# A change to a kernel

A Trainium2 kernel in raw Bass. Each change is traced through the code before it is run; then its result is given, and at the end why.

## The inputs

From the reference program:

~~~python
kernel_name = 'mk_decoder_postln_d1_seqx_r4_1b0175'
~~~

The reference program's inputs, by name, type and shape:

~~~text
x: float32 [8, 256, 512]
ctx_2048: float32 [8, 256, 512]
L0_attn_w_qkv: float32 [1536, 512]
L0_attn_w_proj: float32 [512, 512]
L0_xattn_ssm_kernel: float32 [32, 512]
L0_xattn_D: float32 [32]
L0_ffn_router_w: float32 [8, 512]
L0_ffn_wg: float32 [8, 512, 352]
L0_ffn_wu: float32 [8, 512, 352]
L0_ffn_wd: float32 [8, 352, 512]
L0_ffn_sg: float32 [512, 704]
L0_ffn_su: float32 [512, 704]
L0_ffn_sd: float32 [704, 512]
~~~

## The kernel

This version passes the check below. Parts that the changes do not touch are left out, as marked.

~~~python
from contextlib import ExitStack
import concourse.bass as bass
from concourse import mybir
STAGE = 3
F32 = mybir.dt.float32
F32R = mybir.dt.float32r
BF16 = mybir.dt.bfloat16
I32 = mybir.dt.int32
ALU = mybir.AluOpType
ACT = mybir.ActivationFunctionType
X = mybir.AxisListType.X
ds = bass.ds
P = 128
MAGIC = 12582912.0
MASKED = -1.0e30
LN_EPS = 1e-05
def build(nc, A):
    B, N, C = A["x"].shape
    H, DH = 16, C // 16
    TB = N // P
    NT = B * TB
    KC = C // P
# ... lines 23 to 28 left out
    WCH = 4
# ... lines 30 to 33 left out
    I = N // HK
    E, _, F = A["wg"].shape
    J = 2 * P
    JT = J // P
    RJOBS = (2 * NT * P + E * (J - 1)) // J
# ... lines 39 to 41 left out
    out_tok = A["out"].rearrange("b (t p) c -> p (b t) c", p=P)
    wqkv_v = A["w_qkv"].rearrange("(t p) c -> p t c", p=P)
    xg = nc.dram_tensor("xg", (RJOBS, J, C), F32, kind="Internal").ap()
    yg = nc.dram_tensor("yg", (RJOBS, J, C), F32, kind="Internal").ap()
    xg_rows = xg.rearrange("r j c -> (r j) c")
    yg_rows = yg.rearrange("r j c -> (r j) c")
    wproj_v = A["w_proj"].rearrange("(t p) c -> p t c", p=P)
    with ExitStack() as ctx:
        where = [(nc.sbuf_base + 31) // 32 * 32]
        def sb(name, shape, dt=F32):
            size = 4 if dt in (F32, F32R, I32) else 2
            for n in shape[1:]:
                size *= n
            size = (size + 31) // 32 * 32
            where[0] += size
            assert where[0] <= nc.sbuf_usable_end, (name, where[0])
            return nc.alloc_sbuf_tensor_at(name, shape, dt, offset=where[0] - size)
        def sem(name):
            return ctx.enter_context(nc.semaphore(name))
        xs = sb("xs", [P, NT, C])
        ident = sb("ident", [P, P])
# ... lines 63 to 67 left out
        mhalf = sb("mhalf", [P, NT])
        psum = ctx.enter_context(nc.psum_tensor("psum", [P, 8, 512], F32))
# ... lines 70 to 106 left out
        stats = sb("stats", [P, TB, 6])
# ... lines 108 to 118 left out
        after_a = where[0]
        wraw = sb("wraw", [P, WALL, C])
        wtern = sb("wtern", [P, WALL, C], BF16)
        where[0] = after_a
# ... lines 123 to 166 left out
        s_out = sem("s_out")
# ... lines 168 to 176 left out
        def _(sp):
# ... lines 178 to 199 left out
        def _(pool):
# ... lines 201 to 231 left out
            def low_parts(b):
                for k in range(OG // 2):
                    pool.wait_ge(hi_ready, OG // 2 * b + k + 1)
                    part = slice(2 * k, 2 * k + 2)
# ... lines 236 to 241 left out
        def _(act):
# ... lines 243 to 293 left out
        def _(dve):
# ... lines 295 to 315 left out
            for i in range(WALL // WCH):
                part = slice(i * WCH, (i + 1) * WCH)
# ... lines 318 to 336 left out
                step(b, "scale", nc.vector.tensor_scalar(qs[:], qs_r[:], 127.0, None, ALU.mult))
# ... lines 338 to 356 left out
            def residual(b):
                for t in range(TB):
                    dve.wait_ge(proj_ps, TB * b + t + 1)
                    row = xs[:, ds(TB * b + t, 1), :].rearrange("p a c -> p (a c)")
# ... lines 361 to 365 left out
                ins.then_inc(own_sem["stats"], 1)
                dve.wait_ge(own_sem["stats"], b + 1)
            def variance(b):
# ... lines 369 to 371 left out
                nc.vector.tensor_scalar(ve[:], mv[:, :, 1], LN_EPS, None, ALU.add).then_inc(var_ready, 1)
            def normalise(b):
# ... lines 374 to 378 left out
                for t in range(TB):
                    row = xs[:, ds(TB * b + t, 1), :].rearrange("p a c -> p (a c)")
                    ins = nc.vector.tensor_scalar(row, resid[:, t, :], mv[:, t, 0:1], rstd[:, t:t + 1], ALU.subtract, ALU.mult)
                ins.then_inc(x1_done, 1)
            def attention_rows(b):
# ... lines 384 to 404 left out
                nc.vector.tensor_scalar(aq[:], attn[:], MAGIC, 127.0, ALU.subtract, ALU.min).then_inc(aq_ready, 1)
# ... lines 406 to 427 left out
        def _(pe):
            mm = nc.tensor.matmul
            pe.wait_ge(s_wsum, 1)
            mm(psum[:, 0, 0:2], ones[:], wtot[:], start=True, stop=True).then_inc(s_wtot_ps, 1)
# ... lines 432 to 559 left out
        where[0] = mark_b
# ... lines 561 to 578 left out
        where[0] = max(end_b, end_a)
# ... lines 580 to 602 left out
        with nc.Block() as block:
            @block.sync
            def _(sp):
# ... lines 606 to 615 left out
                if STAGE == 2:
                    sp.wait_ge(x2_done, 1)
                    sp.dma_start(out_tok, xs[:]).then_inc(s_out, 16)
                    sp.wait_ge(s_out, 16)
            @block.gpsimd
            def _(pool):
# ... lines 622 to 630 left out
                def low_part(h, e, first):
                    pool.wait_ge(kvh_ready, h + 1)
                    if not first:
                        pool.wait_ge(y_ps, h - 1)
                    nc.gpsimd.tensor_tensor(kvl[e][:].rearrange("p k n -> p (k n)"), kv[e][:].rearrange("p a n -> p (a n)"),
                                            kvh[e][:].rearrange("p k n -> p (k n)").bitcast(F32), ALU.subtract).then_inc(kvl_ready, 1)
# ... lines 637 to 649 left out
            def _(act):
                for u in range(NT):
                    b, hc = u // 2, u % 2
                    act.wait_ge(cT_ps, u + 1)
                    nc.scalar.activation(cT[:, :, b, hc * P:(hc + 1) * P], psum[:, (2 * u) % 8, :].rearrange("p (k n) -> p k n", n=P),
                                         ACT.Copy).then_inc(cT_done, 1)
                act.wait_ge(cT_done, NT)
                def squares(h, e, first):
# ... lines 658 to 660 left out
                    nc.scalar.activation(kv[e][:, :, 0:I], a[:, :, ds(I * h, I)], ACT.Square).then_inc(kv_sq, 1)
                def high_part(h, e, first):
                    act.wait_ge(kv_sq, h + 1)
                    act.wait_ge(kv_ready, h + 1)
                    if not first:
                        act.wait_ge(y_ps, h - 1)
                    nc.scalar.activation(kvh[e][:].rearrange("p k n -> p (k n)"), kv[e][:].rearrange("p a n -> p (a n)"),
                                         ACT.Copy).then_inc(kvh_ready, 1)
# ... lines 669 to 679 left out
                nc.scalar.activation(g2[:], lnv2[:], ACT.Exp, scale=-0.5).then_inc(g2_ready, 1)
            @block.vector
            def _(dve):
# ... lines 683 to 692 left out
                def scale_by_q(h, e, first):
# ... lines 694 to 698 left out
                    for s in range(I):
                        ys = y[:, :, :, off[s]:off[s] + I - s]
                        last = (I - s - 1) * (I + 1) + 1
# ... lines 702 to 717 left out
                for u in range(NT):
                    dve.wait_ge(yT_ps, u + 1)
                    nc.vector.tensor_tensor(xs[:, u, :], xs[:, u, :], conv_out_bank(u), ALU.add).then_inc(res2, 1)
# ... lines 721 to 724 left out
                nc.vector.bn_stats(stats2[:, NT - 1, :], xs[:, NT - 1, :]).then_inc(own2, 1)
# ... lines 726 to 730 left out
                nc.vector.tensor_scalar(ve2[:], mv2[:, :, 1], LN_EPS, None, ALU.add).then_inc(own2, 1)
# ... lines 732 to 736 left out
                nc.vector.tensor_scalar(n1[:], n2[:], -0.5, 1.5, ALU.mult, ALU.add).then_inc(own2, 1)
# ... lines 738 to 744 left out
            def _(pe):
                mm = nc.tensor.matmul
# ... lines 747 to 786 left out
        UNITS = E + A["sg"].shape[1] // F
        assert UNITS == E + 2
        FT = [(f, min(P, F - f)) for f in range(0, F, P)]
# ... lines 790 to 811 stand in the diff
        keys = sb("keys", [P, NT, E])
        rest = sb("rest", [P, NT, E])
        one1 = sb("one1", [P, NT, E])
        one2 = sb("one2", [P, NT, E])
        both = sb("both", [P, NT, E])
        slots = sb("slots", [P, NT, E])
        before_t = sb("before_t", [P, NT, E])
        count = sb("count", [P, E])
        jobs_e = sb("jobs_e", [P, E])
        end_e = sb("end_e", [P, E])
# ... lines 822 to 849 stand in the diff
        rt_ready = sem("rt_ready")
        lg_ps = sem("lg_ps")
# ... lines 852 to 858 left out
        s_stg = [sem("s_stg_g"), sem("s_stg_u"), sem("s_stg_d")]
        s_row = [sem("s_row0"), sem("s_row1")]
# ... lines 861 to 868 stand in the diff
        hh_ready = sem("hh_ready")
        hl_ready = sem("hl_ready")
        dn_ps = sem("dn_ps")
# ... lines 872 to 907 stand in the diff
                return [(slice(0, P), slice(0, F // P)), (slice(0, F % P), slice(F // P, NF))]
# ... lines 909 to 971 stand in the diff
                pool.wait_ge(slot_ready, 1)
                for t in range(NT):
                    for w in range(2):
# ... lines 975 to 1033 stand in the diff
                def link(ins):
                    chain3[0] += 1
                    ins.then_inc(own3, 1)
                    dve.wait_ge(own3, chain3[0])
# ... lines 1038 to 1059 stand in the diff
                    link(tr(tot, ex[:], X, ALU.add))
                    link(nc.vector.reciprocal(rtot, tot))
                    link(tt(gates[:], ex[:], over(rtot), ALU.mult))
# ... lines 1063 to 1074 left out
                    tt(both[:], one1[:], one2[:], ALU.add).then_inc(both_ready, 1)
                    link(tt(tot, top, top2, ALU.add))
                    link(tsc(tot, tot, 1e-20, None, ALU.add))
# ... lines 1078 to 1083 stand in the diff
                    dve.wait_ge(pre_ps, 1)
                    for t in range(1, NT):
                        link(tt(before_t[:, t, :], before_t[:, t - 1, :], total[:, t - 1, :], ALU.add))
# ... lines 1087 to 1100 left out
                    link(tt(slots[:], slots[:], per_expert(base_e[:]), ALU.add))
                    link(tt(keys[:], slots[:], one1[:], ALU.mult))
                    link(tr(slot_f[:, 0, :], keys[:], X, ALU.add))
# ... lines 1104 to 1114 stand in the diff
                        part = slice(t * P, (t + 1) * P)
                        ins = nc.vector.tensor_tensor(xl[e][:, :, part], psum[:, TR + t, :].rearrange("p (k n) -> p k n", n=P),
                                                      xh[e][:, :, part].bitcast(F32), ALU.subtract)
# ... lines 1118 to 1187 stand in the diff
                pe.wait_ge(s_r, 16)
                for k in range(KC):
# ... lines 1190 to 1212 stand in the diff
                    mm(psum[:, LG, 2 * NT * E:3 * NT * E], ones[:], both[:].rearrange("p t e -> p (t e)"), start=True, stop=True)\
                        .then_inc(pre_ps, 1)
                def turn_rows(m, e):
                    pe.wait_ge(s_row[e], 8 * m + 16 - 8 * e)
                    for t in range(JT):
# ... lines 1218 to 1264 stand in the diff
def kernel(**inputs):
    import numpy as _np
    import concourse.bacc as _bacc
# ... lines 1268 to 1279 left out
~~~

## The check

Each version is built for the chip and then run in the instruction-level simulator with its race detector on. The run must end, and the outputs must be finite and agree with the reference within bounds. A version can fail by a data race, a semaphore race, a deadlock, NaN or inf, wrong values, a read of memory that it has not written, or a refusal by the build. The simulator fills memory that was never written with NaN and refuses most reads of bytes that still belong to an earlier tile.

## Change 1, to the kernel above

~~~diff
--- before.py
+++ after.py
@@ -790,22 +790,29 @@
         NF = len(FT)
         where[0] = mark_b
         stg = [sb("stg_g", [P, KC, F]), sb("stg_u", [P, KC, F]), sb("stg_d", [P, NF, C])]
-        wh = [[sb(f"wh_g{i}", [P, KC, F], F32R), sb(f"wh_u{i}", [P, KC, F], F32R), sb(f"wh_d{i}", [P, NF, C], F32R)] for i in range(2)]
-        wl = [[sb(f"wl_g{i}", [P, KC, F], F32R), sb(f"wl_u{i}", [P, KC, F], F32R), sb(f"wl_d{i}", [P, NF, C], F32R)] for i in range(2)]
+        over_sets, wh, wl = where[0], [], []
+        for i in range(2):
+            wh.append([sb(f"wh_g{i}", [P, KC, F], F32R), sb(f"wh_u{i}", [P, KC, F], F32R), sb(f"wh_d{i}", [P, NF, C], F32R)])
+            wl.append([sb(f"wl_g{i}", [P, KC, F], F32R), sb(f"wl_u{i}", [P, KC, F], F32R), sb(f"wl_d{i}", [P, NF, C], F32R)])
+            if i == 0:
+                end_set = where[0]
+        end_sets, where[0] = where[0], over_sets
+        got = [sb(f"got{i}", [P, JT, 2, C]) for i in range(2)]
+        fin = [sb(f"fin{i}", [P, JT, C]) for i in range(2)]
+        assert where[0] <= end_set
+        where[0] = end_sets
         sil = sb("sil", [P, NF, J])
         hr = sb("hr", [P, NF, J])
-        hh = sb("hh", [P, NF, J], F32R)
-        hl = sb("hl", [P, NF, J], F32R)
+        hh = [sb(f"hh{i}", [P, NF, J], F32R) for i in range(2)]
+        hl = [sb(f"hl{i}", [P, NF, J], F32R) for i in range(2)]
         xrow = [sb(f"xrow{i}", [P, JT, C]) for i in range(2)]
         xh = [sb(f"xh{i}", [P, KC, J], F32R) for i in range(2)]
         xl = [sb(f"xl{i}", [P, KC, J], F32R) for i in range(2)]
         yout = sb("yout", [P, JT, C])
         acc = sb("acc", [P, NT, C])
-        fin = sb("fin", [P, JT, C])
         rin = sb("rin", [E, C])
         rth = sb("rth", [P, KC, E], F32R)
         rtl = sb("rtl", [P, KC, E], F32R)
-        at_got = where[0]
         lg = sb("lg", [P, NT, E])
         ex = sb("ex", [P, NT, E])
         gates = sb("gates", [P, NT, E])
@@ -822,28 +829,26 @@
         base_e = sb("base_e", [P, E])
         le = sb("le", [P, RJOBS, E])
         exp_of = sb("exp_of", [P, RJOBS])
-        routing_end, where[0] = where[0], at_got
-        got = sb("got", [P, JT, 2, C])
-        where[0] = max(where[0], routing_end)
         exp_i = sb("exp_i", [P, RJOBS], I32)
         slot_f = sb("slot_f", [P, 2, NT])
         slot_i = sb("slot_i", [P, 2, NT], I32)
         gate = sb("gate", [P, 2, NT])
         t16 = [sb(f"t16_{i}", [P, NT]) for i in range(6)]
-        mv3 = sb("mv3", [P, JT, 2])
         stats3 = sb("stats3", [P, JT, 6])
-        ve3 = sb("ve3", [P, JT])
+        mv3 = [sb(f"mv3{i}", [P, JT, 2]) for i in range(2)]
+        ve3 = [sb(f"ve3{i}", [P, JT]) for i in range(2)]
         g3 = sb("g3", [P, JT])
         m1 = sb("m1", [P, JT])
         m2 = sb("m2", [P, JT])
-        rstd3 = sb("rstd3", [P, JT])
+        rstd3 = [sb(f"rstd3{i}", [P, JT]) for i in range(2)]
+        shift3 = [sb(f"shift3{i}", [P, JT]) for i in range(2)]
         NA = NT // JT
-        FIRST_B = NA + RJOBS
-        NJ = FIRST_B + NA
+        NE = 6
+        FIRST_R = NA + NE
+        FIRST_B = FIRST_R + RJOBS
+        NJ = FIRST_B + NA - NE
+        LAST_SET = RJOBS + 2
         TR, LG, DN = 5, 7, 3
-        c0_ps = sem("c0_ps")
-        c0_hi = sem("c0_hi")
-        c0_lo = sem("c0_lo")
         s_r = sem("s_r")
         rt_ps = sem("rt_ps")
         rth_ready = sem("rth_ready")
@@ -861,8 +866,10 @@
         xt_ps = sem("xt_ps")
         xh_ready = sem("xh_ready")
         xl_ready = sem("xl_ready")
-        whi_ready = sem("whi_ready")
-        wlo_ready = sem("wlo_ready")
+        whi_gu = sem("whi_gu")
+        wlo_gu = sem("wlo_gu")
+        whi_d = sem("whi_d")
+        wlo_d = sem("wlo_d")
         gu_ps = sem("gu_ps")
         sil_ready = sem("sil_ready")
         hr_ready = sem("hr_ready")
@@ -872,36 +879,56 @@
         down_out = sem("down_out")
         y_copied = sem("y_copied")
         s_y = sem("s_y")
-        s_got = sem("s_got")
+        s_got = [sem("s_got0"), sem("s_got1")]
         got_used = sem("got_used")
-        ownf = {n: sem("ownf_" + n) for n in ("a", "b", "stats", "m1", "m2", "m3", "m4")}
+        own_f = {n: sem("own_f_" + n) for n in ("sum", "stats", "aggr", "m1", "m2", "m3", "m4")}
         ve3_ready = sem("ve3_ready")
         g3_ready = sem("g3_ready")
+        shift_ready = sem("shift_ready")
         fin_ready = sem("fin_ready")
         with nc.Block() as block:
-            def passes(eng, job, between=None):
-                job(0, 0, 0, "a", 0, False)
-                if between is not None:
-                    between()
-                job(1, 1, 0, "a", 1, False)
+            class Job:
+                def __init__(self, kind, c, m, e, wset, wp, own_d=False, next_gu=False):
+                    self.kind, self.c, self.m, self.e, self.wset, self.wp = kind, c, m, e, wset, wp
+                    self.own_d, self.next_gu = own_d, next_gu
+            def job_a(c, e):
+                return Job("a", c, c, e, 0, 0, next_gu=isinstance(c, int) and c == NA - 1)
+            def job_s(c, e):
+                fixed = isinstance(c, int)
+                return Job("s", c, c + NA, (NA + e) % 2, 1, 1, own_d=fixed and c == 0, next_gu=fixed and c == NE - 1)
+            def job_r(c, e):
+                return Job("r", c, c + FIRST_R, (FIRST_R + e) % 2, c + 2, e, own_d=True, next_gu=True)
+            def job_b(c):
+                return Job("b", c, FIRST_B + c - NE, (FIRST_B + c - NE) % 2, LAST_SET, LAST_SET % 2, own_d=(c == NE))
+            def passes(eng, job, after_a=None, after_s=None, before_last=None):
+                job(job_a(0, 0), None)
+                job(job_a(1, 1), job_a(0, 0))
                 with eng.Fori(1, NA // 2 - 1) as i:
                     for e in range(2):
-                        job(2 * i + e, e, 0, "a", 2 * i + e, False)
-                job(NA - 2, 0, 0, "a", NA - 2, False)
-                job(NA - 1, 1, 0, "a", NA - 1, True)
-                job(NA, 0, 1, "r", 0, True)
-                with eng.Fori(0, RJOBS // 2) as i:
-                    for e in range(2):
-                        job(2 * i + NA + 1 + e, 1 - e, 2 * i + 2 + e, "r", 2 * i + 1 + e, True)
-                job(FIRST_B, 1, RJOBS + 1, "b", 0, False)
-                with eng.Fori(0, NA // 2 - 1) as i:
-                    for e in range(2):
-                        job(2 * i + FIRST_B + 1 + e, e, RJOBS + 1, "b", 2 * i + 1 + e, False)
-                job(NJ - 1, (NJ - 1) % 2, RJOBS + 1, "b", NA - 1, False)
-            def last(m):
-                return isinstance(m, int) and m == NJ - 1
-            def w_parity(kind, e):
-                return {"a": 0, "r": 1 - e, "b": (RJOBS + 1) % 2}[kind]
+                        job(job_a(2 * i + e, e), job_a(2 * i + e - 1, 1 - e))
+                job(job_a(NA - 2, 0), job_a(NA - 3, 1))
+                job(job_a(NA - 1, 1), job_a(NA - 2, 0))
+                if after_a is not None:
+                    after_a()
+                job(job_s(0, 0), job_a(NA - 1, 1))
+                if after_s is not None:
+                    after_s()
+                with eng.Fori(0, (NE - 2) // 2) as i:
+                    for e in range(2):
+                        job(job_s(2 * i + 1 + e, 1 - e), job_s(2 * i + e, e))
+                job(job_s(NE - 1, 1), job_s(NE - 2, 0))
+                job(job_r(0, 0), job_s(NE - 1, 1))
+                job(job_r(1, 1), job_r(0, 0))
+                with eng.Fori(1, RJOBS // 2) as i:
+                    for e in range(2):
+                        job(job_r(2 * i + e, e), job_r(2 * i + e - 1, 1 - e))
+                job(job_r(RJOBS - 1, 0), job_r(RJOBS - 2, 1))
+                job(job_b(NE), job_r(RJOBS - 1, 0))
+                for c in range(NE + 1, NA):
+                    job(job_b(c), job_b(c - 1))
+                job(None, job_b(NA - 1))
+            def last(j):
+                return isinstance(j.m, int) and j.m == NJ - 1
             def split_rows(i):
                 if i < 2:
                     return [(slice(0, P), slice(0, KC))]
@@ -909,63 +936,87 @@
             @block.sync
             def _(sp):
                 sp.dma_start(rin[:], A["router"]).then_inc(s_r, 16)
-                def load_weights(wn, first, wg, wu, wd):
-                    for i, w in enumerate((wg, wu, wd)):
-                        if not first:
-                            sp.wait_ge(wlo_ready, 3 * (wn - 1) + i + 1)
-                        if i < 2:
-                            sp.dma_start(stg[i][:], w.rearrange("(k p) f -> p k f", p=P)).then_inc(s_stg[i], 16)
-                        else:
-                            full = F // P
-                            sp.dma_start(stg[2][:, 0:full, :], w[0:full * P, :].rearrange("(k p) c -> p k c", p=P)).then_inc(s_stg[2], 16)
-                            sp.dma_start(stg[2][0:F - full * P, full, :], w[full * P:F, :]).then_inc(s_stg[2], 16)
-                def shared(wn, u, first):
-                    f = slice(u * F, (u + 1) * F)
-                    load_weights(wn, first, A["sg"][:, f], A["su"][:, f], A["sd"][f, :])
-                def routed(wn, r):
-                    e = sp.value_load(exp_i[0:1, ds(r, 1)], min_val=0, max_val=E - 1)
-                    row = lambda name: A[name][ds(e, 1)].rearrange("a p f -> (a p) f")
-                    load_weights(wn, False, row("wg"), row("wu"), row("wd"))
+                def gate_up(n, wg, wu):
+                    for i, w in enumerate((wg, wu)):
+                        if not (isinstance(n, int) and n == 0):
+                            sp.wait_ge(wlo_gu, 2 * (n - 1) + i + 1)
+                        sp.dma_start(stg[i][:], w.rearrange("(k p) f -> p k f", p=P)).then_inc(s_stg[i], 16)
+                def down_weights(n, wd):
+                    if not (isinstance(n, int) and n == 0):
+                        sp.wait_ge(wlo_d, n)
+                    full = F // P
+                    sp.dma_start(stg[2][:, 0:full, :], wd[0:full * P, :].rearrange("(k p) c -> p k c", p=P)).then_inc(s_stg[2], 16)
+                    sp.dma_start(stg[2][0:F - full * P, full, :], wd[full * P:F, :]).then_inc(s_stg[2], 16)
+                def expert(r):
+                    return sp.value_load(exp_i[0:1, ds(r, 1)], min_val=0, max_val=E - 1)
+                def part(name, e):
+                    return A[name][ds(e, 1)].rearrange("a p f -> (a p) f")
+                def routed_gate_up(r):
+                    e = expert(r)
+                    gate_up(r + 2, part("wg", e), part("wu", e))
+                def routed_down(r):
+                    down_weights(r + 2, part("wd", expert(r)))
+                def shared_gate_up(n, u):
+                    gate_up(n, A["sg"][:, u * F:(u + 1) * F], A["su"][:, u * F:(u + 1) * F])
+                def shared_down(n, u):
+                    down_weights(n, A["sd"][u * F:(u + 1) * F, :])
                 def rows_of_tokens(m, e, c):
                     if not (isinstance(m, int) and m < 2):
                         sp.wait_ge(xt_ps, m - 1)
                     sp.dma_start(xrow[e][:], xs[:, ds(JT * c, JT), :]).then_inc(s_row[e], 16)
-                def rows_of_slots(m, e, r):
-                    sp.wait_ge(xt_ps, m - 1)
-                    sp.dma_start(xrow[e][:], xg[ds(r, 1)].rearrange("a (t p) c -> p (a t) c", p=P)).then_inc(s_row[e], 16)
+                def rows_of_slots(r, e):
+                    sp.wait_ge(xt_ps, r + FIRST_R - 1)
+                    buf = (FIRST_R + e) % 2
+                    sp.dma_start(xrow[buf][:], xg[ds(r, 1)].rearrange("a (t p) c -> p (a t) c", p=P)).then_inc(s_row[buf], 16)
                 def store(r):
                     sp.wait_ge(y_copied, r + 1)
                     sp.dma_start(yg[ds(r, 1)].rearrange("a (t p) c -> p (a t) c", p=P), yout[:]).then_inc(s_y, 16)
-                shared(0, 0, True)
-                for m in range(2):
-                    rows_of_tokens(m, m, m)
+                shared_gate_up(0, 0)
+                rows_of_tokens(0, 0, 0)
+                shared_down(0, 0)
+                rows_of_tokens(1, 1, 1)
+                shared_gate_up(1, 1)
+                shared_down(1, 1)
                 with sp.Fori(1, NA // 2) as i:
                     for e in range(2):
                         rows_of_tokens(2 * i + e, e, 2 * i + e)
+                with sp.Fori(0, NE // 2) as i:
+                    for e in range(2):
+                        rows_of_tokens(2 * i + NA + e, (NA + e) % 2, 2 * i + e)
                 sp.wait_ge(slot_ready, 1)
-                routed(1, 0)
+                routed_gate_up(0)
+                routed_down(0)
                 sp.wait_ge(s_scat, 16 * 2 * NT)
                 for r in range(3):
-                    rows_of_slots(NA + r, r % 2, r)
-                routed(2, 1)
-                with sp.Fori(0, (RJOBS - 3) // 2) as i:
-                    for e in range(2):
-                        rows_of_slots(2 * i + NA + 3 + e, 1 - e, 2 * i + 3 + e)
-                        routed(2 * i + 3 + e, 2 * i + 2 + e)
-                        store(2 * i + e)
-                rows_of_tokens(FIRST_B, 1, 0)
-                routed(RJOBS, RJOBS - 1)
-                store(RJOBS - 3)
-                rows_of_tokens(FIRST_B + 1, 0, 1)
-                shared(RJOBS + 1, 1, False)
-                store(RJOBS - 2)
-                rows_of_tokens(FIRST_B + 2, 1, 2)
+                    rows_of_slots(r, r % 2)
+                routed_gate_up(1)
+                def beside(r, e):
+                    fixed = isinstance(r, int)
+                    if not fixed or r + 3 < RJOBS:
+                        rows_of_slots(r + 3, 1 - e)
+                    elif r + 3 - RJOBS < NA - NE:
+                        m = FIRST_R + r + 3
+                        rows_of_tokens(m, m % 2, NE + r + 3 - RJOBS)
+                    if not fixed or r + 2 < RJOBS:
+                        routed_gate_up(r + 2)
+                    elif r + 2 == RJOBS:
+                        shared_gate_up(LAST_SET, 1)
+                    if not fixed or r + 1 < RJOBS:
+                        routed_down(r + 1)
+                    else:
+                        shared_down(LAST_SET, 1)
+                    if not (fixed and r == 0):
+                        store(r - 1)
+                beside(0, 0)
+                with sp.Fori(0, (RJOBS - 4) // 2) as i:
+                    for e in range(2):
+                        beside(2 * i + 1 + e, 1 - e)
+                for r in range(2 * ((RJOBS - 4) // 2) + 1, RJOBS):
+                    beside(r, r % 2)
                 store(RJOBS - 1)
                 for c in range(NA):
-                    if c + 3 < NA:
-                        rows_of_tokens(FIRST_B + c + 3, c % 2, c + 3)
                     sp.wait_ge(fin_ready, c + 1)
-                    sp.dma_start(out_tok[:, JT * c:JT * (c + 1), :], fin[:]).then_inc(s_out, 16)
+                    sp.dma_start(out_tok[:, JT * c:JT * (c + 1), :], fin[c % 2][:]).then_inc(s_out, 16)
                 sp.wait_ge(s_out, 16 * NA)
             @block.gpsimd
             def _(pool):
@@ -975,59 +1026,67 @@
                         nc.gpsimd.indirect_dma_start(out=xg_rows, out_offset=bass.IndirectOffsetOnAxis(slot_i[:, w, t:t + 1], 0),
                                                      in_=xs[:, t, :], in_offset=None).then_inc(s_scat, 16)
                 pool.wait_ge(s_y, 16 * RJOBS)
-                for c in range(NA):
-                    if c:
-                        pool.wait_ge(got_used, c)
+                def fetch(c):
                     for t in range(JT):
                         for w in range(2):
-                            nc.gpsimd.indirect_dma_start(out=got[:, t, w, :], out_offset=None, in_=yg_rows,
+                            nc.gpsimd.indirect_dma_start(out=got[c % 2][:, t, w, :], out_offset=None, in_=yg_rows,
                                                          in_offset=bass.IndirectOffsetOnAxis(slot_i[:, w, JT * c + t:JT * c + t + 1], 0))\
-                              .then_inc(s_got, 16)
+                              .then_inc(s_got[c % 2], 16)
+                fetch(0)
+                fetch(1)
+                for c in range(NA):
                     pool.wait_ge(ve3_ready, c + 1)
-                    nc.gpsimd.tensor_tensor(g3[:], ve3[:], mhalf[:, 0:JT], ALU.pow).then_inc(g3_ready, 1)
+                    if c:
+                        pool.wait_ge(own_f["m4"], c)
+                    nc.gpsimd.tensor_tensor(g3[:], ve3[c % 2][:], mhalf[:, 0:JT], ALU.pow).then_inc(g3_ready, 1)
+                    if c + 2 < NA:
+                        pool.wait_ge(got_used, c + 1)
+                        fetch(c + 2)
             @block.scalar
             def _(act):
                 act.wait_ge(rt_ps, 1)
                 nc.scalar.activation(rth[:], psum[:, LG, 0:KC * E].rearrange("p (k e) -> p k e", e=E), ACT.Copy).then_inc(rth_ready, 1)
-                for t in range(NT):
-                    act.wait_ge(c0_ps, t + 1)
-                    if t >= 4:
-                        act.wait_ge(lg_ps, t - 3)
-                    nc.scalar.activation(xh[t % 2][:, :, t // 2 % 2 * P:(t // 2 % 2 + 1) * P],
-                                         psum[:, t % 4, :].rearrange("p (k n) -> p k n", n=P), ACT.Copy).then_inc(c0_hi, 1)
                 def exponentials():
                     act.wait_ge(lg_ready, 1)
                     nc.scalar.activation(ex[:], lg[:], ACT.Exp).then_inc(ex_ready, 1)
-                def high_weights(wn, e, i):
-                    act.wait_ge(s_stg[i], (16 if i < 2 else 32) * (wn + 1))
+                def high_part(n, e, i):
+                    act.wait_ge(s_stg[i], (16 if i < 2 else 32) * (n + 1))
                     for r, k in split_rows(i):
                         ins = nc.scalar.activation(wh[e][i][r, k, :], stg[i][r, k, :], ACT.Copy)
-                    ins.then_inc(whi_ready, 1)
+                    ins.then_inc(whi_gu if i < 2 else whi_d, 1)
                 def high_rows(m, e):
                     act.wait_ge(xt_ps, m + 1)
                     nc.scalar.activation(xh[e][:].rearrange("p k (t n) -> p t k n", n=P),
                                          psum[:, TR:TR + JT, :].rearrange("p t (k n) -> p t k n", n=P), ACT.Copy).then_inc(xh_ready, 1)
-                def job(m, e, wn, kind, c, splits):
-                    for f, (_, w) in enumerate(FT):
-                        act.wait_ge(gu_ps, NF * m + f + 1)
+                def job(j, prev):
+                    for f, (_, w) in enumerate(FT if j else ()):
+                        act.wait_ge(gu_ps, NF * j.m + f + 1)
                         nc.scalar.activation(sil[0:w, f, :], psum[0:w, f, 0:J], ACT.Silu).then_inc(sil_ready, 1)
-                        act.wait_ge(hr_ready, NF * m + f + 1)
-                        if not (isinstance(m, int) and m == 0):
-                            act.wait_ge(dn_ps, JT * m)
-                        nc.scalar.activation(hh[0:w, f, :], hr[0:w, f, :], ACT.Copy).then_inc(hh_ready, 1)
-                        if f == 0 and not last(m):
-                            high_rows(m + 1, 1 - e)
-                        if splits:
-                            high_weights(wn + 1, 1 - w_parity(kind, e), f)
-                    if kind == "r":
-                        act.wait_ge(dn_ps, JT * m + JT)
-                        if not (isinstance(c, int) and c == 0):
-                            act.wait_ge(s_y, 16 * c)
+                        act.wait_ge(hr_ready, NF * j.m + f + 1)
+                        if not (isinstance(j.m, int) and j.m < 2):
+                            act.wait_ge(dn_ps, JT * (j.m - 1))
+                        nc.scalar.activation(hh[j.e][0:w, f, :], hr[0:w, f, :], ACT.Copy).then_inc(hh_ready, 1)
+                        if f == 0 and not last(j):
+                            high_rows(j.m + 1, 1 - j.e)
+                        if f > 0 and j.next_gu:
+                            high_part(j.wset + 1, 1 - j.wp, f - 1)
+                    if j and j.own_d:
+                        high_part(j.wset, j.wp, 2)
+                    if prev and prev.kind == "r":
+                        act.wait_ge(dn_ps, JT * prev.m + JT)
+                        if not (isinstance(prev.c, int) and prev.c == 0):
+                            act.wait_ge(s_y, 16 * prev.c)
                         nc.scalar.activation(yout[:], psum[:, DN:DN + JT, :], ACT.Copy).then_inc(y_copied, 1)
                 for i in range(3):
-                    high_weights(0, 0, i)
+                    high_part(0, 0, i)
                 high_rows(0, 0)
-                passes(act, job, between=exponentials)
+                passes(act, job, after_a=exponentials)
+                for c in range(NA):
+                    act.wait_ge(shift_ready, c + 1)
+                    for t in range(JT):
+                        f = fin[c % 2][:, t, :]
+                        ins = nc.scalar.activation(f, f, ACT.Identity, bias=shift3[c % 2][:, t:t + 1], scale=rstd3[c % 2][:, t:t + 1])
+                    ins.then_inc(fin_ready, 1)
             @block.vector
             def _(dve):
                 chain3 = [0]
@@ -1038,22 +1097,17 @@
                 dve.wait_ge(rth_ready, 1)
                 nc.vector.tensor_tensor(rtl[:], psum[:, LG, 0:KC * E].rearrange("p (k e) -> p k e", e=E), rth[:].bitcast(F32),
                                         ALU.subtract).then_inc(rt_ready, 1)
-                for t in range(NT):
-                    half = slice(t // 2 % 2 * P, (t // 2 % 2 + 1) * P)
-                    dve.wait_ge(c0_hi, t + 1)
-                    nc.vector.tensor_tensor(xl[t % 2][:, :, half], psum[:, t % 4, :].rearrange("p (k n) -> p k n", n=P),
-                                            xh[t % 2][:, :, half].bitcast(F32), ALU.subtract).then_inc(c0_lo, 1)
                 def over(a):
                     return a.unsqueeze(2).to_broadcast([P, NT, E])
                 def per_expert(a):
                     return a.unsqueeze(1).to_broadcast([P, NT, E])
                 def flat(a):
                     return a[:].rearrange("p t e -> p (t e)")
-                def route():
-                    tt, tr, tsc = nc.vector.tensor_tensor, nc.vector.tensor_reduce, nc.vector.tensor_scalar
-                    top, tot, rtot, k1, k2, top2 = (t[:] for t in t16)
+                tt, tr, tsc = nc.vector.tensor_tensor, nc.vector.tensor_reduce, nc.vector.tensor_scalar
+                top, tot, rtot, k1, k2, top2 = (t[:] for t in t16)
+                def choose():
                     pl = psum[:, LG, 0:NT * E].rearrange("p (t e) -> p t e", e=E)
-                    dve.wait_ge(lg_ps, NT)
+                    dve.wait_ge(lg_ps, NA)
                     link(tr(top, pl, X, ALU.max))
                     tt(lg[:], pl, over(top), ALU.subtract).then_inc(lg_ready, 1)
                     dve.wait_ge(ex_ready, 1)
@@ -1078,6 +1132,7 @@
                     link(nc.vector.reciprocal(rtot, tot))
                     tt(gate[:, 0, :], top, rtot, ALU.mult)
                     link(tt(gate[:, 1, :], top2, rtot, ALU.mult))
+                def place():
                     within = psum[:, LG, NT * E:2 * NT * E].rearrange("p (t e) -> p t e", e=E)
                     total = psum[:, LG, 2 * NT * E:3 * NT * E].rearrange("p (t e) -> p t e", e=E)
                     link(nc.vector.memset(before_t[:, 0, :], 0.0))
@@ -1104,11 +1159,11 @@
                     link(tt(keys[:], slots[:], one2[:], ALU.mult))
                     link(tr(slot_f[:, 1, :], keys[:], X, ALU.add))
                     nc.vector.tensor_copy(slot_i[:], slot_f[:]).then_inc(slot_ready, 1)
-                def low_weights(wn, e, i):
-                    dve.wait_ge(whi_ready, 3 * wn + i + 1)
+                def low_part(n, e, i):
+                    dve.wait_ge(whi_gu if i < 2 else whi_d, 2 * n + i + 1 if i < 2 else n + 1)
                     for r, k in split_rows(i):
                         ins = nc.vector.tensor_tensor(wl[e][i][r, k, :], stg[i][r, k, :], wh[e][i][r, k, :].bitcast(F32), ALU.subtract)
-                    ins.then_inc(wlo_ready, 1)
+                    ins.then_inc(wlo_gu if i < 2 else wlo_d, 1)
                 def low_rows(m, e):
                     dve.wait_ge(xh_ready, m + 1)
                     for t in range(JT):
@@ -1118,70 +1173,82 @@
                     ins.then_inc(xl_ready, 1)
                 def row(a, t):
                     return a[:, ds(t, 1), :].rearrange("p a c -> p (a c)")
-                def job(m, e, wn, kind, c, splits):
-                    first = isinstance(m, int) and m == 0
+                def hidden(j):
                     for f, (_, w) in enumerate(FT):
-                        dve.wait_ge(sil_ready, NF * m + f + 1)
-                        if not first:
-                            dve.wait_ge(hl_ready, NF * m + f + 1 - NF)
+                        dve.wait_ge(sil_ready, NF * j.m + f + 1)
+                        if not (isinstance(j.m, int) and j.m == 0):
+                            dve.wait_ge(hl_ready, NF * j.m + f + 1 - NF)
                         nc.vector.tensor_tensor(hr[0:w, f, :], sil[0:w, f, :], psum[0:w, f, J:2 * J], ALU.mult).then_inc(hr_ready, 1)
-                        dve.wait_ge(hh_ready, NF * m + f + 1)
-                        nc.vector.tensor_tensor(hl[0:w, f, :], hr[0:w, f, :], hh[0:w, f, :].bitcast(F32), ALU.subtract).then_inc(hl_ready, 1)
-                        if f == 0 and not last(m):
-                            low_rows(m + 1, 1 - e)
-                        if splits:
-                            low_weights(wn + 1, 1 - w_parity(kind, e), f)
-                    if kind == "r":
-                        return
-                    dve.wait_ge(dn_ps, JT * m + JT)
-                    if kind == "a":
-                        for t in range(JT):
-                            ins = nc.vector.tensor_tensor(row(acc, JT * c + t), row(xs, JT * c + t), psum[:, DN + t, :], ALU.add)
-                        ins.then_inc(down_out, 1)
-                        return
-                    if not (isinstance(c, int) and c == 0):
-                        dve.wait_ge(s_out, 16 * c)
-                    f0 = fin
+                        dve.wait_ge(hh_ready, NF * j.m + f + 1)
+                        nc.vector.tensor_tensor(hl[j.e][0:w, f, :], hr[0:w, f, :], hh[j.e][0:w, f, :].bitcast(F32), ALU.subtract)\
+                          .then_inc(hl_ready, 1)
+                        if f == 0 and not last(j):
+                            low_rows(j.m + 1, 1 - j.e)
+                        if f > 0 and j.next_gu:
+                            low_part(j.wset + 1, 1 - j.wp, f - 1)
+                    if j.own_d:
+                        low_part(j.wset, j.wp, 2)
+                def down_into_acc(prev):
+                    dve.wait_ge(dn_ps, JT * prev.m + JT)
                     for t in range(JT):
-                        ins = nc.vector.tensor_tensor(f0[:, t, :], row(acc, JT * c + t), psum[:, DN + t, :], ALU.add)
+                        so_far = xs if prev.kind == "a" else acc
+                        ins = nc.vector.tensor_tensor(row(acc, JT * prev.c + t), row(so_far, JT * prev.c + t), psum[:, DN + t, :], ALU.add)
                     ins.then_inc(down_out, 1)
-                    for w in range(2):
-                        dve.wait_ge(s_got, 16 * 2 * JT * (c + 1))
-                        dve.wait_ge(down_out, NA + c + 1) if w == 0 else dve.wait_ge(ownf["a"], c + 1)
-                        for t in range(JT):
-                            g = gate[:, w, :][:, ds(JT * c + t, 1)]
-                            ins = nc.vector.scalar_tensor_tensor(f0[:, t, :], got[:, t, w, :], g, f0[:, t, :], ALU.mult, ALU.add)
-                        if w == 0:
-                            ins.then_inc(ownf["a"], 1)
-                        else:
-                            ins.then_inc(got_used, 1)
+                def job(j, prev):
+                    if j:
+                        hidden(j)
+                    if j and last(j):
+                        gather_rows(0, 0)
+                        gather_rows(1, 1)
+                    if prev and prev.kind != "r":
+                        down_into_acc(prev)
+                def gather_rows(c, e):
+                    f = fin[e]
+                    fixed = isinstance(c, int)
+                    nth = 8 * JT * c * 2 + (32 * JT if e == 0 else 16 * JT)
+                    dve.wait_ge(s_got[e], nth)
+                    if not (fixed and c < 2):
+                        dve.wait_ge(s_out, 16 * c - 16)
+                    for t in range(JT):
+                        g = gate[:, 0, :][:, ds(JT * c + t, 1)]
+                        ins = nc.vector.scalar_tensor_tensor(f[:, t, :], got[e][:, t, 0, :], g, row(acc, JT * c + t), ALU.mult, ALU.add)
+                    ins.then_inc(own_f["sum"], 1)
+                    dve.wait_ge(own_f["sum"], c + 1)
+                    for t in range(JT):
+                        g = gate[:, 1, :][:, ds(JT * c + t, 1)]
+                        ins = nc.vector.scalar_tensor_tensor(f[:, t, :], got[e][:, t, 1, :], g, f[:, t, :], ALU.mult, ALU.add)
+                    ins.then_inc(got_used, 1)
                     dve.wait_ge(got_used, c + 1)
                     for t in range(JT):
-                        ins = nc.vector.bn_stats(stats3[:, t, :], f0[:, t, :])
-                    ins.then_inc(ownf["stats"], 1)
-                    dve.wait_ge(ownf["stats"], c + 1)
-                    nc.vector.tensor_scalar(m2[:], stats3[:, :, 0], 1.0, None, ALU.mult)
+                        ins = nc.vector.bn_stats(stats3[:, t, :], f[:, t, :])
+                    ins.then_inc(own_f["stats"], 1)
+                    dve.wait_ge(own_f["stats"], c + 1)
+                    if not (fixed and c == 0):
+                        scales(c - 1, 1 - e)
                     for t in range(JT):
-                        ins = nc.vector.bn_aggr(mv3[:, t, :], stats3[:, t, :])
-                    ins.then_inc(ownf["b"], 1)
-                    dve.wait_ge(ownf["b"], c + 1)
-                    nc.vector.tensor_scalar(ve3[:], mv3[:, :, 1], LN_EPS, None, ALU.add).then_inc(ve3_ready, 1)
+                        ins = nc.vector.bn_aggr(mv3[e][:, t, :], stats3[:, t, :])
+                    ins.then_inc(own_f["aggr"], 1)
+                    dve.wait_ge(own_f["aggr"], c + 1)
+                    nc.vector.tensor_scalar(ve3[e][:], mv3[e][:, :, 1], LN_EPS, None, ALU.add).then_inc(ve3_ready, 1)
+                def scales(c, e):
                     dve.wait_ge(g3_ready, c + 1)
-                    nc.vector.tensor_tensor(m1[:], g3[:], g3[:], ALU.mult).then_inc(ownf["m1"], 1)
-                    dve.wait_ge(ownf["m1"], c + 1)
-                    nc.vector.tensor_tensor(m2[:], m1[:], ve3[:], ALU.mult).then_inc(ownf["m2"], 1)
-                    dve.wait_ge(ownf["m2"], c + 1)
-                    nc.vector.tensor_scalar(m1[:], m2[:], -0.5, 1.5, ALU.mult, ALU.add).then_inc(ownf["m3"], 1)
-                    dve.wait_ge(ownf["m3"], c + 1)
-                    nc.vector.tensor_tensor(rstd3[:], m1[:], g3[:], ALU.mult).then_inc(ownf["m4"], 1)
-                    dve.wait_ge(ownf["m4"], c + 1)
-                    for t in range(JT):
-                        ins = nc.vector.tensor_scalar(f0[:, t, :], f0[:, t, :], mv3[:, t, 0:1], rstd3[:, t:t + 1], ALU.subtract, ALU.mult)
-                    ins.then_inc(fin_ready, 1)
+                    nc.vector.tensor_tensor(m1[:], g3[:], g3[:], ALU.mult).then_inc(own_f["m1"], 1)
+                    dve.wait_ge(own_f["m1"], c + 1)
+                    nc.vector.tensor_tensor(m2[:], m1[:], ve3[e][:], ALU.mult).then_inc(own_f["m2"], 1)
+                    dve.wait_ge(own_f["m2"], c + 1)
+                    nc.vector.tensor_scalar(m1[:], m2[:], -0.5, 1.5, ALU.mult, ALU.add).then_inc(own_f["m3"], 1)
+                    dve.wait_ge(own_f["m3"], c + 1)
+                    nc.vector.tensor_tensor(rstd3[e][:], m1[:], g3[:], ALU.mult).then_inc(own_f["m4"], 1)
+                    dve.wait_ge(own_f["m4"], c + 1)
+                    nc.vector.scalar_tensor_tensor(shift3[e][:], mv3[e][:, :, 0], -1.0, rstd3[e][:], ALU.mult, ALU.mult).then_inc(shift_ready, 1)
                 for i in range(3):
-                    low_weights(0, 0, i)
+                    low_part(0, 0, i)
                 low_rows(0, 0)
-                passes(dve, job, between=route)
+                passes(dve, job, after_a=choose, after_s=place)
+                with dve.Fori(1, NA // 2) as i:
+                    for e in range(2):
+                        gather_rows(2 * i + e, e)
+                scales(NA - 1, (NA - 1) % 2)
             @block.tensor
             def _(pe):
                 mm = nc.tensor.matmul
@@ -1190,23 +1257,13 @@
                     ins = nc.tensor.transpose(psum[:, LG, k * E:(k + 1) * E], rin[:, k * P:(k + 1) * P], ident[0:E, 0:E])
                 ins.then_inc(rt_ps, 1)
                 pe.wait_ge(rt_ready, 1)
-                def logits(t):
-                    half = slice(t // 2 % 2 * P, (t // 2 % 2 + 1) * P)
-                    pe.wait_ge(c0_lo, t + 1)
-                    for k in range(KC):
-                        for xx, rr in ((xh, rth), (xl, rth), (xh, rtl)):
-                            ins = mm(psum[:, LG, t * E:(t + 1) * E], xx[t % 2][:, k, half], rr[:, k, :],
-                                     start=(k == 0 and xx is xh and rr is rth), stop=(k == KC - 1 and rr is rtl))
+                def logits(c, e):
+                    for t in range(JT):
+                        for k in range(KC):
+                            for xx, rr in ((xh, rth), (xl, rth), (xh, rtl)):
+                                ins = mm(psum[:, LG, ds((JT * c + t) * E, E)], xx[e][:, k, t * P:(t + 1) * P], rr[:, k, :],
+                                         start=(k == 0 and xx is xh and rr is rth), stop=(k == KC - 1 and rr is rtl))
                     ins.then_inc(lg_ps, 1)
-                for t in range(NT):
-                    if t >= 4:
-                        pe.wait_ge(c0_lo, t - 3)
-                    for k in range(KC):
-                        ins = nc.tensor.transpose(psum[:, t % 4, k * P:(k + 1) * P], xs[:, t, k * P:(k + 1) * P], ident[:])
-                    ins.then_inc(c0_ps, 1)
-                    if t:
-                        logits(t - 1)
-                logits(NT - 1)
                 def prefix():
                     pe.wait_ge(both_ready, 1)
                     mm(psum[:, LG, NT * E:2 * NT * E], below[:], both[:].rearrange("p t e -> p (t e)"), start=True, stop=True)
@@ -1218,47 +1275,53 @@
                         for k in range(KC):
                             ins = nc.tensor.transpose(psum[:, TR + t, k * P:(k + 1) * P], xrow[e][:, t, k * P:(k + 1) * P], ident[:])
                     ins.then_inc(xt_ps, 1)
-                def down_banks_free(kind, c):
-                    start = isinstance(c, int) and c == 0
-                    if kind == "a" and not start:
-                        pe.wait_ge(down_out, c)
-                    elif kind == "r" and start:
-                        pe.wait_ge(down_out, NA)
-                    elif kind == "r":
-                        pe.wait_ge(y_copied, c)
-                    elif kind == "b" and start:
+                def down_banks_free(j):
+                    if j.kind == "r":
+                        if isinstance(j.c, int) and j.c == 0:
+                            pe.wait_ge(down_out, FIRST_R)
+                        else:
+                            pe.wait_ge(y_copied, j.c)
+                    elif j.kind == "b" and j.c == NE:
                         pe.wait_ge(y_copied, RJOBS)
-                    elif kind == "b":
-                        pe.wait_ge(down_out, c + NA)
-                def job(m, e, wn, kind, c, splits):
-                    first = isinstance(m, int) and m == 0
-                    wp = w_parity(kind, e)
-                    pe.wait_ge(xl_ready, m + 1)
-                    if isinstance(m, int) and m in (0, FIRST_B) or kind == "r":
-                        pe.wait_ge(wlo_ready, 3 * wn + 3)
+                    elif j.kind == "a":
+                        if not (isinstance(j.c, int) and j.c == 0):
+                            pe.wait_ge(down_out, j.c)
+                    else:
+                        pe.wait_ge(down_out, j.c + NA)
+                def gate_and_up(j):
+                    pe.wait_ge(xl_ready, j.m + 1)
+                    pe.wait_ge(wlo_gu, 2 * j.wset + 2)
                     for f, (f0, w) in enumerate(FT):
-                        if not first:
-                            pe.wait_ge(hr_ready, NF * m + f + 1 - NF)
+                        if not (isinstance(j.m, int) and j.m == 0):
+                            pe.wait_ge(hr_ready, NF * j.m + f + 1 - NF)
                         for i in range(2):
                             for k in range(KC):
                                 for ww, xx in ((wh, xh), (wh, xl), (wl, xh)):
-                                    ins = mm(psum[0:w, f, i * J:(i + 1) * J], ww[wp][i][:, k, f0:f0 + w], xx[e][:, k, :],
+                                    ins = mm(psum[0:w, f, i * J:(i + 1) * J], ww[j.wp][i][:, k, f0:f0 + w], xx[j.e][:, k, :],
                                              start=(k == 0 and ww is wh and xx is xh), stop=(k == KC - 1 and ww is wl))
                         ins.then_inc(gu_ps, 1)
-                        if f == 0 and not last(m):
-                            turn_rows(m + 1, 1 - e)
+                        if f == 0 and not last(j):
+                            turn_rows(j.m + 1, 1 - j.e)
+                        if f == 0 and j.kind == "a":
+                            logits(j.c, j.e)
+                def down(j):
+                    pe.wait_ge(wlo_d, j.wset + 1)
+                    down_banks_free(j)
                     for f, (f0, w) in enumerate(FT):
-                        pe.wait_ge(hl_ready, NF * m + f + 1)
+                        pe.wait_ge(hl_ready, NF * j.m + f + 1)
                         for t in range(JT):
-                            if f == 0 and t == 0:
-                                down_banks_free(kind, c)
                             for aa, ww in ((hh, wh), (hl, wh), (hh, wl)):
-                                ins = mm(psum[:, DN + t, :], aa[0:w, f, t * P:(t + 1) * P], ww[wp][2][0:w, f, :],
+                                ins = mm(psum[:, DN + t, :], aa[j.e][0:w, f, t * P:(t + 1) * P], ww[j.wp][2][0:w, f, :],
                                          start=(f == 0 and aa is hh and ww is wh), stop=(f == NF - 1 and ww is wl))
                             if f == NF - 1:
                                 ins.then_inc(dn_ps, 1)
+                def job(j, prev):
+                    if j:
+                        gate_and_up(j)
+                    if prev:
+                        down(prev)
                 turn_rows(0, 0)
-                passes(pe, job, between=prefix)
+                passes(pe, job, after_s=prefix)
 _NAMES = {"x": "x", "ctx": "ctx_2048", "w_qkv": "L0_attn_w_qkv", "w_proj": "L0_attn_w_proj", "ssm": "L0_xattn_ssm_kernel",
           "D": "L0_xattn_D", "router": "L0_ffn_router_w", "wg": "L0_ffn_wg", "wu": "L0_ffn_wu", "wd": "L0_ffn_wd",
           "sg": "L0_ffn_sg", "su": "L0_ffn_su", "sd": "L0_ffn_sd"}
~~~

### Trace

1. Hunks in order.
- Layout: `got` and `fin`, two each, placed over weight set 0. `hh`, `hl`, `mv3`, `ve3`, `rstd3` doubled, `shift3` new. `NE = 6` jobs for shared unit 1 move ahead of the routed jobs.
- Semaphores: `c0_*` removed, `whi`/`wlo` split into `_gu` and `_d`, `s_got` split in two, `shift_ready` added.
- `passes`: `Job` objects with a previous job, whose down projection runs one job late.
- SP: `gate_up`, `down_weights`, `beside`. Pool: `fetch` two ahead.
- ACT: `high_part`, final normalisation. DVE: `choose`/`place`, `hidden`, `gather_rows`, `scales`.
- PE: `logits` inside kind "a" jobs, `gate_and_up`, `down`.

2. Sizes. A 512-wide bank viewed as (k n) gives KC=4, C=512. J=256, JT=2. Banks 0..2 below `DN`=3 give NF=3. `3 * NT * E` must fit bank 7, and SP loads at most three "b" rows, so NA=8, NT=16, E=8 fit. RJOBS = (4096+2040)//256 = 23. Then FIRST_R=14, FIRST_B=37, NJ=39, LAST_SET=25. B and E themselves are the first sizes of `x` and `wg`, both 8.

3. Does `passes` cover every job? a0, a1, i=1..2 gives a2..a5, then a6, a7. s0, i=0..1 gives s1..s4, then s5. r0, r1, i=1..10 gives r2..r21, then r22. b6 and b7, with m=37 and 38, then None. Every m from 0 to 38 occurs once and `e` equals m's parity. The `prev` of each loop body has the right c and parity: `job_r(2 * i + e - 1, 1 - e)` for i=1, e=0 is r1, buffer 1.

4. Weight counts. `whi_gu` reaches 2 at the start, 4 in a7, 6 in s5, and 2(c+4) in r_c, ending at 52 in r22. PE waits `2 * j.wset + 2`: 2, 4, 2c+6, 52. `whi_d` is 1, then 2 in s0, c+3 in r_c, 26 in b6. `down` waits `j.wset + 1`, which matches. r22 is set 24, parity 0; b is set 25, parity 1.

5. Can a split overwrite weights in use? In r_c, ACT writes gate of parity 1-e after `gu_ps` for f=1. The reader r_{c-1} ran earlier on PE, whose matmuls complete in order. The own down set of r_c was last read by `down(r_{c-2})`, issued in job r_{c-1}, before any `gu_ps` of r_c. DVE's low part follows ACT's. Ordered.

6. SP against the others. Before the routed part, m=13 waits `xt_ps` 12, reached in job 10; `place` runs before s1, so `slot_ready` is not blocked. Set 2 waits `wlo_gu` 3, 4 (a7) and `wlo_d` 2 (s0). Rows r=2 wait `xt_ps` 15, met in job 13 once r0's rows are in. Set 3 waits 5, 6, from s5.
Middle: job r_c needs set c+3's gate, loaded in `beside(c - 1)`, which waits only on work of r_{c-1}; its own down weights come from the same call. The loop covers r=1..18 and the tail 19..22. r=20 loads m=37 and r=21 loads m=38 and set 25's gate/up; r=22 loads its down weights after `wlo_d` 25. No cycle. `s_row` for m=37: 8*37+8=304=16*19, and there are 19 odd rows through 37.

7. `yout`: copying r_{c-1} in job r_c waits `s_y` 16(c-1), which store(c-2) in `beside(c - 1)` supplies. `store(RJOBS - 1)` waits `y_copied` 23, produced in b6. Closed.

8. Down banks 3 and 4. a_c waits `down_out` c; s_c waits c+8; r0 waits 14, after s5 is drained in DVE's job r0; r_c waits `y_copied` c; b6 waits 23; b7 waits 15, and b6 makes 15. The same chain orders `acc`: s0's down waits `down_out` 8, so a0's rows are complete before DVE reads them.

9. `hh[j.e]`: m waits `dn_ps` 2(m-1), the completion of down(m-2), the last reader. It is issued in PE's job m-1, ahead of job m. `hl` follows `hh_ready`. TR banks: PE's `xl_ready` m+1 wait stands before `turn_rows(m + 1)`.

10. Logits replace the c0 prologue. `xh[e]` and `xl[e]` are ready by `xl_ready`. Their overwrite for m+2 needs `xt_ps` m+3, behind logits(m) in PE order. `start=True` clears bank 7's bits, but earlier groups there are finished and only bits are cleared, as the Trainium skill's PSUM page says. `lg_ps` rises once per job to 8, and `choose` waits `NA`. PE touches bank 7 again only after `both_ready`, and `place` reads it after `pre_ps`. The router transposes' region is consumed before `rt_ready`. Names shared by `choose` and `place` are hoisted; lines 1063-1074 and 1087-1100 are left out.

11. Overlay of `got`/`fin`. They take 16384+8192=24576 bytes. Set 0 takes 2(32F+6144), at least 28736 for F>256, so the assert holds. Is set 0 dead? down(r22), its last reader, raises `dn_ps`, then `y_copied` 23, the last store, `s_y` 368, and only then `fetch(0)`. `fin` is first written after `s_got`. Set 25 lies in the other half. Ordered.

12. Space otherwise: hh/hl +6144, fin -4096, the old 8192-byte `got` overlay shrinks to about 6080 of routing data, and small tiles add 160. Growth is about 96 bytes; the full total cannot be formed.

13. Gather counts. Each fetch adds 64. Chunk 0 waits 64, chunk 2 waits 64+64, chunk 1 waits 32+32, chunk 3 waits 96+32; all exact. The DMA page warns about two DMAs sharing a semaphore; fetch(c+2) follows `got_used` c+1, so one chunk is in flight per semaphore.

14. Does `s_out` mix two stores? `gather_rows(c)` waits 16(c-1) before `scales(c - 1)`. At that point only shifts 0..c-2 exist, so only c-1 stores can be issued, and the wait needs all of them. This frees `fin[c % 2]`, and ACT's reads of `rstd3`/`shift3` of chunk c-2 are finished too.

15. Tail cycle? DVE in b7 waits for `s_got`, which depends on b6 only. Pool computes g3 for c=0 after `ve3_ready` 1; DVE's gather 1 then runs scales(0). Pool c=1 waits `m4` 1, already raised there. Last: scales(7) waits g3 8, with pool needing `m4` 7 from gather 7. It ends.

16. Acc for chunks 6 and 7 is read without `down_out`, same engine. Could that be stale, as the VectorE page warns? Several waits on later DVE completions (`sum`, `got_used`, `stats` of chunks 2..5) stand between. RAW steps inside `scales` all have waits.

17. Arithmetic: shift = (mean * -1) * rstd, and ACT gives f*rstd+shift, equal to (f-mean)*rstd. ACTIVATE accepts per-partition scale and bias. Operands sit in SBUF, start partition 0; Pool touches no PSUM.

18. Forecast. No fault was found. The riskiest access is `fetch(0)` writing over weight set 0, closed by `pool.wait_ge(s_y, 16 * RJOBS)`. Remaining doubt: the dynamic PSUM slice in `logits`, the 96 bytes, and lines left out. A pass is expected.

Verdict before the run: it passes the check (chance of passing: 83 in 100).

### Result

The version passed the check.

## Why change 1 passed

A near version failed with a data race:

~~~text
PsumBankConflict: PSUM bank conflict (core 0): PE WRITE(psum) and the earlier DVE READ(psum) both use PSUM bank 3, partitions 0-31, and nothing orders them: the earlier instruction is DVE instruction #1370 and engine PE is only synchronized with DVE instructions through #1369.
Prior Instruction I-4578 : DVE TensorTensor wait:S[dn_ps]>=28 out=[dt.float32@acc_2829_set+5120:[[8192, 128], [1, 512]]] in=[dt.float32@acc_2829_set+5120:[[8192, 128], [1, 512]], dt.float32@psum_set+1536:[[4096, 128], [1, 512]]] op=AluOpType.add 
[cut]
~~~

From that version to this one:

~~~diff
--- before.py
+++ after.py
@@ -919,7 +919,9 @@
                 job(job_s(NE - 1, 1), job_s(NE - 2, 0))
                 job(job_r(0, 0), job_s(NE - 1, 1))
-                with eng.Fori(0, RJOBS // 2) as i:
-                    for e in range(2):
-                        job(job_r(2 * i + 1 + e, 1 - e), job_r(2 * i + e, e))
+                job(job_r(1, 1), job_r(0, 0))
+                with eng.Fori(1, RJOBS // 2) as i:
+                    for e in range(2):
+                        job(job_r(2 * i + e, e), job_r(2 * i + e - 1, 1 - e))
+                job(job_r(RJOBS - 1, 0), job_r(RJOBS - 2, 1))
                 job(job_b(NE), job_r(RJOBS - 1, 0))
                 for c in range(NE + 1, NA):
@@ -1074,8 +1076,5 @@
                         act.wait_ge(dn_ps, JT * prev.m + JT)
                         if not (isinstance(prev.c, int) and prev.c == 0):
-                            if isinstance(prev.c, int):
-                                act.wait_ge(s_y, 16 * prev.c)
-                            else:
-                                act.wait_ge(s_y, 16 * prev.c)
+                            act.wait_ge(s_y, 16 * prev.c)
                         nc.scalar.activation(yout[:], psum[:, DN:DN + JT, :], ACT.Copy).then_inc(y_copied, 1)
                 for i in range(3):
@@ -1085,6 +1084,4 @@
                 for c in range(NA):
                     act.wait_ge(shift_ready, c + 1)
-                    if c >= 2:
-                        pass
                     for t in range(JT):
                         f = fin[c % 2][:, t, :]
~~~

The place most easily broken is the hand-over of bank 3, where `DN`=3, from s5 to r0. DVE drains s5 through `down_into_acc`. The first down projection of kind "r" may overwrite that bank only after `pe.wait_ge(down_out, FIRST_R)`, that is, `down_out` 14. `down_banks_free` picks that wait only under `isinstance(j.c, int) and j.c == 0`. Here `job(job_r(1, 1), job_r(0, 0))` stands outside the loop, so `prev.c` is the integer 0 when r0's down is emitted.

The near version emitted that down inside `eng.Fori(0, RJOBS // 2)` with `job_r(2 * i + e, e)` as `prev`. There `c` is a loop expression, so the code takes `pe.wait_ge(y_copied, j.c)`, which is a wait for 0 on the first trip.

The message fits. `dn_ps`>=28 is JT*13+2, so job 13, s5. PSUM offset 1536 is 3*512, bank 3, and PE is synchronised one DVE instruction short of that read. The cut message does not print the PE instruction; it is likely r0's first down matmul.

The deciding wait rule comes from the code. The bank rule is in the message and in the Trainium skill's PSUM page.

The trace in hindsight. The forecast was right. Step 8 decided it ("r0 waits 14, after s5 is drained in DVE's job r0"), together with step 3's listing of r0 and r1 ahead of the loop. The trace did not say that the 14 depends on `prev.c` being a Python integer, which is the point where the near version fails. Its riskiest access, `fetch(0)` over weight set 0, is closed by the line it quotes, but the near run did not test it. The pass settles for the simulator the doubts over the dynamic PSUM slice in `logits`, the 96 bytes of growth and the lines left out. It settles nothing about the chip.

To carry over. When a job is delayed by one and passed as `prev`, check for each `isinstance(..., int)` guard whether the first job of a kind reaches it as a Python integer or as a loop expression. A boundary wait vanishes silently in the second case.
